# A change to a kernel

A Trainium2 kernel in raw Bass. Each change is traced through the code before it is run; then its result is given, and at the end why.

## The inputs

From the reference program:

~~~python
kernel_name = 'mk_decoder_postln_d1_seqx_r8_62f7e4'
~~~

The reference program's inputs, by name, type and shape:

~~~text
x: float32 [32, 128, 128]
ctx_1024: float32 [32, 128, 128]
mask_BxS2_ik1: int32 [32, 128]
L0_attn_ln1_g: float32 [128]
L0_attn_ln1_b: float32 [128]
L0_attn_ln2_g: float32 [128]
L0_attn_ln2_b: float32 [128]
L0_attn_ln3_g: float32 [128]
L0_attn_ln3_b: float32 [128]
L0_attn_w_pot: float32 [128, 2]
L0_attn_b_pot: float32 [2]
L0_attn_w_bk: float32 [2, 128]
L0_attn_b_bk: float32 [128]
L0_attn_w_qkv: float32 [128, 1536]
L0_attn_b_qkv: float32 [1536]
L0_attn_w_out: float32 [512, 128]
L0_attn_b_out: float32 [128]
L0_attn_w_ff1: float32 [128, 512]
L0_attn_b_ff1: float32 [512]
L0_attn_w_ff2: float32 [512, 128]
L0_attn_b_ff2: float32 [128]
L0_xattn_Wq: float32 [128, 128]
L0_xattn_bq: float32 [128]
L0_xattn_Wk: float32 [128, 128]
L0_xattn_bk: float32 [128]
L0_xattn_Wv: float32 [128, 128]
L0_xattn_bv: float32 [128]
L0_xattn_Wo: float32 [128, 128]
L0_xattn_bo: float32 [128]
L0_ffn_Wr: float32 [8, 128]
L0_ffn_W1: float32 [8, 512, 128]
L0_ffn_b1: float32 [8, 512]
L0_ffn_W2: float32 [8, 128, 512]
L0_ffn_b2: float32 [8, 128]
~~~

## The kernel

This version passes the check below. Parts that the changes do not touch are left out, as marked.

~~~python
from contextlib import ExitStack
import numpy as np
import concourse.bass as bass
from concourse import mybir
F32 = mybir.dt.float32
BF16 = mybir.dt.bfloat16
U32 = mybir.dt.uint32
F32R = mybir.dt.float32r
I32 = mybir.dt.int32
ALU = mybir.AluOpType
ACT = mybir.ActivationFunctionType
AX = mybir.AxisListType
P = 128
SEQS = 32
T = 4
G = SEQS // T
GT = T * P
HEADS, HD = 8, 64
PAIRS = HEADS // 2
XH, XD = 16, 8
XC = XH // 4
FF = 512
FC = FF // P
EXP = 8
# ... lines 25 to 30 stand in the diff
MASKED = -100.0
CL = 8
# ... lines 33 to 61 left out
def bass_decoder(nc, A):
    ctx = ExitStack()
    with ctx:
        def sb(name, shape, dt=F32):
            return ctx.enter_context(nc.sbuf_tensor(name, shape, dt))
        def sem(name):
            return ctx.enter_context(nc.semaphore(name))
# ... lines 69 to 73 left out
        after = sb("after", [P, P])
# ... lines 75 to 79 left out
        mask_i = sb("mask_i", [P, GT], I32)
        mask_b = sb("mask_b", [P, GT], BF16)
# ... lines 82 to 89 left out
        w_bk_bc = sb("w_bk_bc", [P, 2, P])
        b_bk_bc = sb("b_bk_bc", [P, P])
# ... lines 92 to 98 stand in the diff
        w_ff1 = sb("w_ff1", [P, FF])
        b_ff1, bg_ff1 = sb("b_ff1", [P, FC]), sb("bg_ff1", [P, FC])
# ... lines 101 to 110 left out
        w1_t = sb("w1_t", [P, EXP, FF + FC])
# ... lines 112 to 114 left out
        iota_t = sb("iota_t", [1, TILES])
        counts = sb("counts", [P, EXP])
# ... lines 117 to 125 stand in the diff
        n_tiles_i = sb("n_tiles_i", [P, EXP], I32)
        n_tiles = sb("n_tiles", [P, EXP])
# ... lines 128 to 130 left out
        tab_f = sb("tab_f", [1, 2, TILES])
        tab = sb("tab", [1, 2, TILES], I32)
# ... lines 133 to 135 left out
        vpad = sb("vpad", [P, T, XH, 32])
        negmax = [sb(f"negmax{n}", [P, 4, 32]) for n in range(2)]
# ... lines 138 to 144 stand in the diff
        zpot_row = sb("zpot_row", [2, SEQS * P])
        zpot_seq = sb("zpot_seq", [2 * SEQS, P])
# ... lines 147 to 169 left out
        frac = sb("frac", [2 * SEQS, 2, P])
        neg_id = sb("neg_id", [SEQS, SEQS])
# ... lines 172 to 177 stand in the diff
        xqT = sb("xqT", [P, GT])
        x1 = sb("x1", [P, T, P])
# ... lines 180 to 184 left out
        xnT = sb("xnT", [P, GT])
# ... lines 186 to 189 left out
        qT, kT = sb("qT", [P, PAIRS, GT]), sb("kT", [P, PAIRS, GT])
# ... lines 191 to 195 left out
        at = [mix[:, 1, n * GT * 2:(n + 1) * GT * 2].rearrange("p (r a n) -> p r a n", r=2, a=PAIRS)
              for n in range(2)]
        hebT = [sb(f"hebT{n}", [P, PAIRS, P]) for n in range(2)]
        hT = sb("hT", [P, FC, GT])
        ctxT = sb("ctxT", [P, GT])
        xa = sb("xa", [P, T, P])
        xab = sb("xab", [P, T, P])
        high, low = sb("high", [P, GT], F32R), sb("low", [P, GT], F32R)
        qr, kr = sb("qr", [P, XC, GT], F32R), sb("kr", [P, XC, GT], F32R)
        qm = [sb(f"qm{n}", [P, XC, P], F32R) for n in range(2)]
        cT = [sb(f"cT{n}", [P, XC, P]) for n in range(2)]
# ... lines 207 to 213 stand in the diff
        top_f = sb("top_f", [P, T, TOPK])
        onehot = sb("onehot", [P, T, TOPK, EXP], BF16)
# ... lines 216 to 220 left out
        picked = sb("picked", [P, T, TOPK, EXP])
        slot_f = sb("slot_f", [P, T, TOPK])
        slot_u = sb("slot_u", [P, T, TOPK], U32)
        xt = [xn[:, n, :] for n in range(UNROLL)]
        xtT = [xnT[:, n * P:(n + 1) * P] for n in range(2)]
        w1c = [qT[:, :, :].rearrange("p a n -> p (a n)")[:, n * (FF + FC):(n + 1) * (FF + FC)]
# ... lines 227 to 233 stand in the diff
            "p (t k n) -> p t k n", t=T, k=TOPK) for m in range(4)]
        acc = [x1, x1b, xbk, cumg]
# ... lines 236 to 239 left out
        out_tiles = [x2, xb]
# ... lines 241 to 250 left out
        pool_const = sem("pool_const")
# ... lines 252 to 272 left out
        xn_ready = sem("xn_ready")
# ... lines 274 to 276 left out
        negmax_ready = sem("negmax_ready")
        rsum_ready = sem("rsum_ready")
# ... lines 279 to 288 stand in the diff
        x_in = [sem(f"x_in{n}") for n in range(UNROLL)]
        home_in = [sem(f"home_in{n}") for n in range(2 * UNROLL)]
# ... lines 291 to 300 left out
        dve_held, pool_held, sp_held, act_held = (
            sem("dve_held"), sem("pool_held"), sem("sp_held"), sem("act_held"))
# ... lines 303 to 311 stand in the diff
        def take(pe, g, name):
# ... lines 313 to 315 left out
        def filled(eng, g, name):
            b = BANK[name]
            eng.wait_ge(full[b], nth(g, name) + 1)
            return bank[b]
        def drained(eng, g, name):
            eng.wait_ge(free[BANK[name]], nth(g, name) + 2)
        def settled(eng, g, name):
            b = BANK[name]
            eng.wait_ge(free[b], g * PER_GROUP[b] + (FIRST[b] + 1))
        def pad(eng, experts):
            for e in experts:
# ... lines 327 to 333 stand in the diff
        PRE_LOADS = [
            (w_pot[:, :], A["w_pot"]), (b_pot[:, :], A["b_pot"]),
            (ln1_g[:, :], A["ln1_g"]), (ln1_b[:, :], A["ln1_b"]), (ident[:, :], A["ident"]),
            (antid[:, :], A["antid"]), (fold_id[:, :], A["fold_id"]),
        ]
        LOADS = [
            (tri[:, :], A["tri"]), (after[:, :], A["after"]), (future[:, :], A["future"]),
            (pos_only[:, :], A["pos_only"]),
            (ln2_g[:, :], A["ln2_g"]), (ln2_b[:, :], A["ln2_b"]),
            (ln3_g[:, :], A["ln3_g"]), (ln3_b[:, :], A["ln3_b"]),
            (w_bk_bc[:, 0, :], A["w_bk"][0:1, :].broadcast_to([P, P])),
            (w_bk_bc[:, 1, :], A["w_bk"][1:2, :].broadcast_to([P, P])),
            (b_bk_bc[:, :], A["b_bk"].broadcast_to([P, P])),
            (w_qkv[:, :], A["w_qkv"]), (b_qk[:, :], A["b_qk"]), (b_v_row[:, :], A["b_v"]),
            (w_out[:, :, :], A["w_out"]), (b_out_bc[:, :], A["b_out"].broadcast_to([P, P])),
            (w_ff1[:, :], A["w_ff1"]), (b_ff1[:, :], A["b_ff1"]), (w_ff2[:, :, :], A["w_ff2"]),
            (b_ff2_bc[:, :], A["b_ff2"].broadcast_to([P, P])),
            (wq_t[:, :], A["wq_t"]), (wk_t[:, :], A["wk_t"]),
            (bq_col[:, :], A["bq"]), (bk_col[:, :], A["bk"]),
            (q_ones[:, :], A["q_ones"]), (k_ones[:, :], A["k_ones"]),
            (place[:, :, :], A["place"]),
# ... lines 355 to 362 stand in the diff
            (w1_t[:, :, :], A["w1_t"]), (w2_t[:, :, :, :], A["w2_t"]),
            (b2_bc[:, :, :], A["b2"].unsqueeze(0).broadcast_to([P, EXP, P])),
        ]
        @block.sync
        def _(sp):
            for dst, src in PRE_LOADS:
                sp.dma_start(dst, src).then_inc(pre_loaded, 16)
            for q in range(4):
                part = slice(q * 2 * GT, (q + 1) * 2 * GT)
                sp.dma_start(xT_all[:, part], A["xT"][:, part]).then_inc(xT_loaded[q], 16)
            for q in range(4):
                sp.dma_start(x_all[:, 8 * q:8 * q + 8, :],
# ... lines 375 to 382 stand in the diff
            sp.wait_ge(green_ready, 1)
            sp.dma_start(ctxT[:, :], A["ctxT"][:, 0:GT]).then_inc(ctx_loaded, 16)
            load_mask(0)
            with sp.Fori(0, G - 1) as g:
# ... lines 387 to 401 stand in the diff
            pad(sp, range(0, EXP, 2))
            sp.wait_ge(table_ready, 1)
            rows = [row_of(n) for n in range(UNROLL)]
            sp.wait_ge(padded, 16 * EXP)
            sp.wait_ge(scattered, 16 * SEQS * TOPK)
# ... lines 407 to 421 stand in the diff
                row = row_of(n)
                row_in(n, n, row)
                home_of(n, row, None)
            with sp.Fori(0, TILES // (2 * UNROLL) - 1) as i:
                for n in range(2 * UNROLL):
                    j = i * (2 * UNROLL) + (2 * UNROLL + n)
                    row = row_of(j)
                    row_in(j, n, row)
                    home_of(n, row, i * 32 + (16 + 16 * (n // UNROLL)))
            for n in range(UNROLL):
                sp.wait_ge(y_out[n], 16 * (TILES // UNROLL))
            both = ys[0:SEQS * P * TOPK, :].rearrange("(s p k) n -> p s (k n)", p=P, k=TOPK)
            def rows_back(g, n):
                sp.wait_ge(combined, g * T + T)
                sp.sem_inc(sp_held, 1)
                sp.dma_start(two_rows[n].rearrange("p t k n -> p t (k n)"), both[:, bass.ds(g * T, T), :]
                             ).then_inc(y_back[n], 16)
            def store(g, n):
                sp.wait_ge(outc_ready, g + 1 + 4)
                sp.sem_inc(sp_held, 1)
                sp.dma_start(A["out"][:, bass.ds(g * T, T), :], out_tiles[n][:, :, :]).then_inc(stored[n], 16)
# ... lines 443 to 453 left out
        def _(act):
            for n in range(G):
                act.wait_ge(zrow_mm, n + 1)
                nc.scalar.activation(zpot_row[:, n * GT:(n + 1) * GT], bank[n % 2][0:2, :],
                                     ACT.Copy).then_inc(zrow_copied, 1)
# ... lines 459 to 474 left out
            def drain(g, name, dst, func=ACT.Copy, bias=None, scale=1.0, src=None):
# ... lines 476 to 505 left out
            with act.Fori(0, G) as g:
# ... lines 507 to 523 left out
                for t in range(T):
                    for i in range(4):
                        drain(g, f"st{t}i{i}", pT[t % 2][:, i, :, :].rearrange("p c n -> p (c n)"), ACT.Exp)
                    drain(g, f"xpv{t}", cT[t % 2][:, :, :].rearrange("p c n -> p (c n)"))
                    if t < 2:
# ... lines 529 to 534 stand in the diff
            act.wait_ge(ends_ready, 1)
            pad(act, range(1, EXP, 2))
            act.sem_inc(gelu_done, 2)
            def gelu(j, n):
                act.wait_ge(h_mm, j + 1 + 2)
                act.wait_ge(y_mm, j + 1)
                for c in range(FC):
                    ins = nc.scalar.activation(hx[n][:, c, :], bank[2 + n][:, c * P:(c + 1) * P], ACT.Gelu,
                                               bias=w1c[n][:, FF + c:FF + c + 1])
                ins.then_inc(gelu_done, 1)
            in_turn = 6 * UNROLL
            with act.Fori(0, TILES // in_turn) as i:
                for n in range(in_turn):
                    gelu(i * in_turn + n, n % 2)
            def first_part(g, m, turns):
# ... lines 550 to 552 left out
                act.sem_inc(act_held, 1)
                for t in range(T):
                    ins = nc.scalar.activation(part[n][:, t, :], two_rows[m][:, t, 0, :], ACT.Copy,
                                               scale=gate_all[:, bass.ds(g * T + t, 1), 0])
# ... lines 557 to 576 left out
        def _(pool):
            nc.gpsimd.memset(ones[:, :], 1.0).then_inc(pool_const, 1)
            nc.gpsimd.memset(mean_w[:, :], 1.0 / P).then_inc(pool_const, 1)
            nc.gpsimd.memset(minus_half[:, :], -0.5).then_inc(pool_const, 1)
# ... lines 581 to 592 stand in the diff
            nc.gpsimd.memset(vpad[:, :, :, XD:XD + 1], 1.0).then_inc(pool_const, 1)
            pool.wait_ge(mv1_ready, 1)
# ... lines 595 to 605 left out
            nc.gpsimd.tensor_copy(place_r[:, :, :], place[:, :, :]).then_inc(folded, 1)
# ... lines 607 to 613 left out
            pool.sem_inc(pool_held, 1)
            nc.gpsimd.tensor_scalar(w_qkv[:, :], w_qkv[:, :], ln2_g[:, 0:1], None, ALU.mult).then_inc(folded, 1)
            nc.gpsimd.tensor_scalar(w_ff1[:, :], w_ff1[:, :], ln3_g[:, 0:1], None, ALU.mult).then_inc(folded, 1)
# ... lines 617 to 623 stand in the diff
                pool.sem_inc(pool_held, 1)
                nc.gpsimd.tensor_scalar(vare[:, t:t + 1], mv[:, t, 1:2], EPS, None, ALU.add
# ... lines 626 to 629 left out
            def first_sums(k):
                nc.gpsimd.tensor_tensor(
                    xbk[:, :, :], x_all[:, bass.ds(k * T, T), :],
                    b_bk_bc[:, :].unsqueeze(1).broadcast_to([P, T, P]), ALU.add).then_inc(xbk_ready, 1)
                nc.gpsimd.tensor_tensor(
                    cumg[:, :, :], gamma[:, bass.ds(k * T, T)].unsqueeze(2).broadcast_to([P, T, P]),
                    tri[:, :].unsqueeze(1).broadcast_to([P, T, P]), ALU.mult).then_inc(cumg_ready, 1)
            def masks(k):
                pool.wait_ge(mask_loaded, k * 16 + 16)
                pool.sem_inc(pool_held, 1)
                nc.gpsimd.tensor_copy(mask_b[:, :], mask_i[:, :]).then_inc(maskb_ready, 1)
            def residuals(k):
                nc.gpsimd.tensor_tensor(
                    x1b[:, :, :], x1[:, :, :],
                    b_out_bc[:, :].unsqueeze(1).broadcast_to([P, T, P]), ALU.add).then_inc(x1b_ready, 1)
                nc.gpsimd.tensor_tensor(
                    xf[:, :, :], x_all[:, bass.ds(k * T, T), :],
                    b_ff2_bc[:, :].unsqueeze(1).broadcast_to([P, T, P]), ALU.add).then_inc(xf_ready, 1)
            first_sums(0)
            masks(0)
# ... lines 650 to 661 stand in the diff
                first_sums(g + 1)
                pool.wait_ge(xf_ready, g + 1)
# ... lines 664 to 668 left out
                    ln_scale(g, LNA, t)
                pool.wait_ge(xn_ready, ln_nth(g, LNA, T - 1) + 1)
# ... lines 671 to 677 stand in the diff
                for t in range(T):
                    ln_scale(g, LNB, t)
# ... lines 680 to 704 stand in the diff
                    results_out(i * (2 * UNROLL) + n, n, i * 16 + 16)
            def first_sum(g, m):
# ... lines 707 to 709 left out
                pool.sem_inc(pool_held, 1)
                nc.gpsimd.tensor_tensor(acc[m][:, :, :], part[n][:, :, :], x_all[:, bass.ds(g * T, T), :],
                                        ALU.add).then_inc(sum0_ready, 1)
            def last_scale(g, m):
                pool.wait_ge(mvc_ready, g * T + T)
                pool.sem_inc(pool_held, 1)
# ... lines 716 to 724 left out
                pool.sem_inc(pool_held, 1)
                nc.gpsimd.tensor_scalar(shiftc[m][:, :], shiftc[m][:, :], -1.0, None, ALU.mult
                                        ).then_inc(rstdc_ready, 1)
            pool.sem_inc(sum0_ready, 2)
            pool.sem_inc(outc_ready, 4)
# ... lines 730 to 738 left out
        @block.vector
        def _(dve):
# ... lines 741 to 747 stand in the diff
                                    ).then_inc(lnb_ready, 1)
            dve.wait_ge(wmean_mm, 1)
# ... lines 750 to 764 left out
            nc.vector.tensor_tensor(
                zpot[:, :, :], bank[4][:, 0:2 * SEQS].rearrange("p (a s) -> p a s", a=2),
                rstd1[:, :].unsqueeze(1).broadcast_to([P, 2, SEQS]), ALU.mult).then_inc(zlink, 1)
# ... lines 768 to 791 left out
            rows = 2 * SEQS
            link(nc.vector.tensor_copy(d_row[:, :, :].rearrange("p a n -> p (a n)"), bank[5][0:rows, 0:2 * P]))
# ... lines 794 to 797 left out
            for j in range(CL):
                y1 = Y[:, j + 1, :, :, :]
                side(nc.vector.tensor_tensor(
                    Ya[:, :, :, :].rearrange("p a b c -> p (a b) c"), y1.rearrange("p a b c -> p (a b) c"),
                    dre[:, :, j].unsqueeze(1).broadcast_to([rows, 4, CN]), ALU.mult))
                link(nc.vector.tensor_tensor(
                    Yb[:, :, :, :], y1[:, :, ::-1, :],
                    dim[:, :, :, j].unsqueeze(1).broadcast_to([rows, 2, 2, CN]), ALU.mult))
# ... lines 806 to 817 left out
            link(nc.vector.tensor_tensor(Cs[:, :, :], Cf, crec[:, :].unsqueeze(2).broadcast_to([rows, CN, 16]),
                                         ALU.mult))
            for c in range(CN - 1):
                link(nc.vector.tensor_tensor(
                    Sp[:, :, :], Cs[:, c, :].rearrange("p (o n) -> p o n", o=4),
                    S[:, c, :].unsqueeze(1).broadcast_to([rows, 4, 4]), ALU.mult))
# ... lines 824 to 830 left out
            for Sx, Zx, Px in ((Sa, Z, Pr), (Sb, Zb, Pi)):
                link(nc.vector.tensor_tensor(
                    Zx[:, :, :, :].rearrange("p j n c -> p j (n c)"), Yf,
                    Sx[:, :, :, :].rearrange("p a b c -> p (a b c)").unsqueeze(1).broadcast_to(
                        [rows, CL + 1, 4 * CN]), ALU.mult))
# ... lines 836 to 875 left out
            def ln_stats(g, stage, t, src):
                dve.wait_ge(sum_ready, ln_nth(g, stage, t) + 1)
                nc.vector.bn_stats(stats[:, t, :], src).then_inc(bn_ready, 1)
            def ln_moments(g, stage, t):
                dve.wait_ge(bn_ready, ln_nth(g, stage, t) + 1)
                dve.sem_inc(dve_held, 1)
                nc.vector.bn_aggr(mv[:, t, :], stats[:, t, :]).then_inc(mv_ready, 1)
            def ln_apply(g, stage, t, src, dst):
                dve.wait_ge(rstd_ready, ln_nth(g, stage, t) + 1)
                nc.vector.tensor_scalar(dst, src, mv[:, t, 0:1], rstd[:, t:t + 1], ALU.subtract,
                                        ALU.mult).then_inc(xn_ready, 1)
# ... lines 887 to 937 left out
            dve.sem_inc(xb_free, 1)
# ... lines 939 to 946 left out
            with dve.Fori(0, G) as g:
                def heb_sum(t):
# ... lines 949 to 954 left out
                    dve.sem_inc(sum_ready, 1)
# ... lines 956 to 971 left out
                def residual_stats(stage, name, t, src):
                    drained(dve, g, name)
                    dve.sem_inc(sum_ready, 1)
# ... lines 975 to 982 left out
                def maxima(t):
# ... lines 984 to 991 left out
                    nc.vector.tensor_tensor(
                        qm[t % 2][:, :, :], b[:, 0:P].unsqueeze(1).broadcast_to([P, XC, P]),
                        qr[:, :, t * P:(t + 1) * P].bitcast(F32), ALU.add).then_inc(free[BANK[f"mT{t}"]], 1)
                def normalise(t):
# ... lines 996 to 999 left out
                    nc.vector.tensor_tensor(
                        cx[:, t, :, :], heads[:, :, 0:XD],
                        rsum[:, t, :].unsqueeze(2).broadcast_to([P, XH, XD]), ALU.mult
# ... lines 1003 to 1016 left out
                for t in range(T + 2):
                    if t < T:
                        residual(f"xo{t}", x2[:, t, :], xab[:, t, :])
                    if 0 <= t - 1 < T:
                        residual_stats(LNB, f"xo{t - 1}", t - 1, x2[:, t - 1, :])
# ... lines 1022 to 1027 stand in the diff
                decayed(g, 0)
                b = filled(dve, g, "rl")
# ... lines 1030 to 1032 left out
                dve.sem_inc(dve_held, 1)
# ... lines 1034 to 1037 left out
                dve.sem_inc(dve_held, 1)
# ... lines 1039 to 1044 left out
                nc.vector.tensor_copy(top_f[:, :, :], top_i[:, :, 0:TOPK]).then_inc(route_link, 1)
                dve.wait_ge(route_link, g * 6 + 3)
                nc.vector.tensor_tensor(
                    onehot[:, :, :, :].rearrange("p t k e -> p (t k) e"),
                    iota_e[:, :].unsqueeze(1).broadcast_to([P, T * TOPK, EXP]),
                    top_f[:, :, :].rearrange("p t k -> p (t k)").unsqueeze(2).broadcast_to(
                        [P, T * TOPK, EXP]), ALU.is_equal).then_inc(route_link, 1)
# ... lines 1052 to 1058 left out
                nc.vector.reciprocal(gate_all[:, bass.ds(g * T, T), 0], wsum[:, :])
                nc.vector.reciprocal(wrec[:, :], wsum[:, :]).then_inc(route_link, 1)
                dve.wait_ge(route_link, g * 6 + 6)
                nc.vector.tensor_tensor(gate_all[:, bass.ds(g * T, T), 1], ratio[:, :], wrec[:, :], ALU.mult)
                keys_low(g, g + 1)
                b = filled(dve, g, "rank")
                nc.vector.tensor_tensor(
                    places[:, :, :], b[:, 0:T * EXP].rearrange("p (t e) -> p t e", t=T),
                    counts[:, :].unsqueeze(1).broadcast_to([P, T, EXP]), ALU.add).then_inc(places_ready, 1)
# ... lines 1068 to 1070 left out
                for k in range(TOPK):
                    ins = nc.vector.tensor_tensor(picked[:, :, k, :], onehot[:, :, k, :], places[:, :, :],
                                                  ALU.mult)
                ins.then_inc(places_ready, 1)
                dve.wait_ge(places_ready, g * 3 + 2)
# ... lines 1076 to 1082 stand in the diff
                tl[0] += 1
                ins.then_inc(table_link, 1)
# ... lines 1085 to 1092 left out
            tlink(nc.vector.tensor_scalar(step_rows[:, :], n_tiles[:, :], -float(P), float(REGION), ALU.mult,
# ... lines 1094 to 1098 left out
            tlink(nc.vector.tensor_tensor(
                begun, iota_t[:, :].unsqueeze(1).broadcast_to([1, EXP - 1, TILES]),
                starts[:, 1:EXP].unsqueeze(2).broadcast_to([1, EXP - 1, TILES]), ALU.is_ge))
            tlink(nc.vector.tensor_tensor(
                begun_w, begun,
                step_rows[0:1, 0:EXP - 1].unsqueeze(2).broadcast_to([1, EXP - 1, TILES]), ALU.mult))
# ... lines 1105 to 1111 left out
            dve.sem_inc(turned_copied, 2)
            dve.sem_inc(y_added, 2)
            dve.sem_inc(combined, 4 * T)
            for n in range(2):
                dve.sem_inc(stored[n], 1)
# ... lines 1117 to 1120 left out
            def weights(j, n):
                e = dve.value_load(tab[0:1, 0, bass.ds(j, 1)], min_val=0, max_val=EXP - 1)
                dve.wait_ge(gelu_done, j + 1)
                nc.vector.tensor_copy(w1c[n], w1_t[:, bass.ds(e, 1), :].rearrange("p a n -> p (a n)")
                                      ).then_inc(w1_in, 1)
            def results(j, i, n):
                e = dve.value_load(tab[0:1, 0, bass.ds(j, 1)], min_val=0, max_val=EXP - 1)
# ... lines 1128 to 1130 left out
                nc.vector.tensor_tensor(ysb[n], bank[4 + n % 2][:, 0:P],
                                        b2_bc[:, bass.ds(e, 1), :].rearrange("p a n -> p (a n)"), ALU.add
# ... lines 1133 to 1143 left out
            with dve.Fori(0, TILES // UNROLL - 2) as i:
# ... lines 1145 to 1148 left out
            for n in range(UNROLL):
                j = TILES - UNROLL + n
                if j + 2 < TILES:
                    turned_rows(j + 2, n % 2)
                    weights(j + 2, n % 2)
                results(j, TILES // UNROLL - 2, n)
            def combine(g, m):
                n = m % 2
                dve.wait_ge(sum0_ready, g + 1 + 2)
                for t in range(T):
                    nc.vector.scalar_tensor_tensor(
                        out=acc[m][:, t, :], in0=two_rows[m][:, t, 1, :],
                        scalar=gate_all[:, bass.ds(g * T + t, 1), 1],
# ... lines 1162 to 1165 left out
                for t in range(T):
                    dve.wait_ge(bnc_ready, g * T + t + 1)
                    dve.sem_inc(dve_held, 1)
# ... lines 1169 to 1171 left out
                    combine(i * 4 + m, m)
        @block.tensor
# ... lines 1174 to 1180 stand in the diff
            mm(bank[3][:, 0:2], lnb_cols[:, 0, :], w_pot[:, :], start=True, stop=False)
            mm(bank[3][:, 0:2], ones[0:1, :], b_pot[:, :], start=False, stop=True).then_inc(potbias_mm, 1)
            pe.wait_ge(wpotc_ready, 1)
            for n in range(G):
# ... lines 1185 to 1188 left out
                mm(bank[n % 2][0:2, :], w_potc[:, :], xT_all[:, n * GT:(n + 1) * GT], start=True,
# ... lines 1190 to 1204 left out
            mm(bank[2][:, :], lnb_cols[:, 1, :], w_qkv[:, 2 * FF:3 * FF], start=True, stop=False)
            mm(bank[2][:, :], ones[0:1, :], b_v_row[:, :], start=False, stop=True).then_inc(bias_mm, 1)
# ... lines 1207 to 1219 left out
            for b in range(NB):
                pe.sem_inc(free[b], 1)
# ... lines 1222 to 1225 left out
            def spin(b, n, first=0):
                for _ in range(n):
                    mm(b[:, tile(first).start:], ident_b[:, :],
                       future_b[:, :].unsqueeze(1).broadcast_to([P, T - first, P]), start=True, stop=True)
            def turn(g, name, stage, src, spins=(0, 0, 0, 0)):
                b = take(pe, g, name)
                for t in range(T):
                    spin(b, spins[t], t)
                    pe.wait_ge(xn_ready, ln_nth(g, stage, t) + 1)
# ... lines 1235 to 1257 left out
            def keys(g, p):
                wide(g, f"k{p}", w_qkv[:, FF + p * P:FF + (p + 1) * P], xqT[:, :])
            def values(g, t):
                wide(g, f"v{t}", xqT[:, tile(t)], w_qkv[:, 2 * FF:3 * FF])
# ... lines 1262 to 1266 left out
            def scores(g, t):
# ... lines 1268 to 1270 left out
                for p in range(PAIRS):
                    for r in range(2):
                        rows = slice(HD * r, HD * r + HD)
                        ins = mm(halves[r][:, tile(p)], kT[rows, p, tile(t)], qT[rows, p, tile(t)],
# ... lines 1275 to 1312 left out
            with pe.Fori(0, G) as g:
# ... lines 1314 to 1364 left out
                def max_scores(t):
# ... lines 1366 to 1373 left out
                    for c in range(XC):
                        for i in range(4):
                            rows = slice(32 * i, 32 * i + 32)
# ... lines 1377 to 1387 left out
                def key_scores(t):
                    drained(pe, g, f"mT{t}")
                    b = [take(pe, g, f"st{t}i{i}") for i in range(4)]
                    for c in range(XC):
                        for i in range(4):
                            rows = slice(32 * i, 32 * i + 32)
# ... lines 1394 to 1454 left out
                for t in range(T - 1):
                    later = T - 1 - t
                    mm(b[:, (t + 1) * EXP:T * EXP], ones_b[:, :],
                       chosen[:, t, :].unsqueeze(1).broadcast_to([P, later, EXP]), start=False, stop=True,
                       skip_group_check=True)
                for t in range(T):
                    ins = mm(b[:, T * EXP:T * EXP + EXP], ones_b[:, :], chosen[:, t, :], start=(t == 0),
# ... lines 1462 to 1468 left out
            pe.sem_inc(turned, UNROLL)
            pe.sem_inc(h_mm, 2)
            pe.sem_inc(y_mm, 2)
            def turn_rows(j, i, n):
                pe.wait_ge(x_in[n], i * 16 + 16)
                pe.wait_ge(turned_copied, j + 1)
                nc.tensor.transpose(bank[n % 2][:, 0:P], xt[n], ident[:, :]).then_inc(turned, 1)
# ... lines 1476 to 1483 left out
            def outputs(j, n):
                e = pe.value_load(tab[0:1, 0, bass.ds(j, 1)], min_val=0, max_val=EXP - 1)
                pe.wait_ge(gelu_done, j + 1 + 2)
                pe.wait_ge(y_added, j + 1)
                for c in range(FC):
                    ins = mm(bank[4 + n % 2][:, 0:P], hx[n % 2][:, c, :],
                             w2_t[:, bass.ds(e, 1), c, :].rearrange("p a n -> p (a n)"), start=(c == 0),
# ... lines 1491 to 1495 left out
            with pe.Fori(0, TILES // UNROLL - 1) as i:
# ... lines 1497 to 1501 left out
            for n in range(UNROLL):
                j = TILES - UNROLL + n
                if j + 2 < TILES:
                    turn_rows(j + 2, (j + 2) // UNROLL, (j + 2) % UNROLL)
                if j + 1 < TILES:
                    hidden(j + 1, n + 1)
                outputs(j, n)
def host_layout(inp):
    f = {k: np.asarray(v) for k, v in inp.items()}
    i128 = np.arange(P)
    c = np.ascontiguousarray
    head, d = np.divmod(np.arange(32), XD)
    place = np.zeros((XC, 32, 4, 4, 32), np.float32)
    for which, copies in enumerate(((0, 1), (2,), (0, 2), (1,))):
        for n in copies:
            place[:, np.arange(32), which, head, n * XD + d] = 1.0
    row_one = np.zeros((4, 32, XC), np.float32)
    row_one[:, 24, :] = 1.0
    k_one = np.zeros((4, 32, XC), np.float32)
    for n in range(XC):
        k_one[:, 28 + n, n] = 1.0
    pos = np.zeros((P, 4, 32), np.float32)
    pos[:, :, 24] = MASKED
    b = f["L0_attn_b_qkv"]
    return {
        "x": c(f["x"].transpose(1, 0, 2)), "xT": c(f["x"].reshape(SEQS * P, P).T),
        "ctxT": c(f["ctx_1024"].reshape(SEQS * P, P).T), "mask": c(f["mask_BxS2_ik1"].reshape(1, -1)),
        "w_pot": f["L0_attn_w_pot"], "b_pot": f["L0_attn_b_pot"].reshape(1, 2),
        "ln1_g": f["L0_attn_ln1_g"].reshape(P, 1), "ln1_b": f["L0_attn_ln1_b"].reshape(P, 1),
        "ln2_g": f["L0_attn_ln2_g"].reshape(P, 1), "ln2_b": f["L0_attn_ln2_b"].reshape(P, 1),
        "ln3_g": f["L0_attn_ln3_g"].reshape(P, 1), "ln3_b": f["L0_attn_ln3_b"].reshape(P, 1),
        "ident": np.eye(P, dtype=np.float32), "antid": c(np.eye(P, dtype=np.float32)[::-1]),
        "tri": (i128[:, None] <= i128[None, :]).astype(np.float32),
        "after": (i128[:, None] > i128[None, :]).astype(np.float32),
        "future": (i128[None, :] < i128[:, None]).astype(np.float32) * np.float32(FAR),
        "pos_only": pos.reshape(P, P), "place": place.reshape(P, 4, P),
        "fold_id": c(np.tile(np.eye(SEQS, dtype=np.float32), (2, 1))),
        "w_bk": f["L0_attn_w_bk"], "b_bk": f["L0_attn_b_bk"].reshape(1, P),
        "w_qkv": f["L0_attn_w_qkv"], "b_qk": c(b[:2 * FF].reshape(2 * PAIRS, P).T),
        "b_v": c(b[2 * FF:].reshape(1, FF)),
        "w_out": c(f["L0_attn_w_out"].reshape(PAIRS, P, P).transpose(1, 0, 2)),
        "b_out": f["L0_attn_b_out"].reshape(1, P),
        "w_ff1": f["L0_attn_w_ff1"], "b_ff1": c(f["L0_attn_b_ff1"].reshape(FC, P).T),
        "w_ff2": c(f["L0_attn_w_ff2"].reshape(FC, P, P).transpose(1, 0, 2)),
        "b_ff2": f["L0_attn_b_ff2"].reshape(1, P),
        "wq_t": c(f["L0_xattn_Wq"].T), "wk_t": c(f["L0_xattn_Wk"].T),
        "bq": f["L0_xattn_bq"].reshape(P, 1), "bk": f["L0_xattn_bk"].reshape(P, 1),
        "q_ones": row_one.reshape(P, XC), "k_ones": k_one.reshape(P, XC),
        "wv_t": c(f["L0_xattn_Wv"].T), "wo_t": c(f["L0_xattn_Wo"].T),
        "bv": f["L0_xattn_bv"].reshape(P, 1), "bo": f["L0_xattn_bo"].reshape(1, P),
        "wr_t": c(f["L0_ffn_Wr"].T),
        "w1_t": c(np.concatenate([f["L0_ffn_W1"].transpose(2, 0, 1),
                                  f["L0_ffn_b1"].reshape(EXP, FC, P).transpose(2, 0, 1)], axis=2)),
        "w2_t": c(f["L0_ffn_W2"].reshape(EXP, P, FC, P).transpose(3, 0, 2, 1)),
# ... lines 1556 to 1563 stand in the diff
def kernel(**inputs):
    import concourse.bacc as bacc
    from concourse.bass_utils import run_bass_kernel_spmd
    arrays = {"in_" + k: np.ascontiguousarray(v) for k, v in host_layout(inputs).items()}
    nc = bacc.Bacc("TRN2", target_bir_lowering=False, num_devices=1)
    A = {k[3:]: nc.dram_tensor(k, v.shape, mybir.dt.from_np(v.dtype), kind="ExternalInput").ap()
         for k, v in arrays.items()}
    A["out"] = nc.dram_tensor("out", (P, SEQS, P), F32, kind="ExternalOutput").ap()
    bass_decoder(nc, A)
    r = run_bass_kernel_spmd(nc, [arrays], core_ids=[0])
    return np.ascontiguousarray(r.results[0]["out"].transpose(1, 0, 2))
~~~

## The check

Each version is built for the chip and then run in the instruction-level simulator with its race detector on. The run must end, and the outputs must be finite and agree with the reference within bounds. A version can fail by a data race, a semaphore race, a deadlock, NaN or inf, wrong values, a read of memory that it has not written, or a refusal by the build. The simulator fills memory that was never written with NaN and refuses most reads of bytes that still belong to an earlier tile. The race detector takes semaphore waits and drains, with what follows from them, as order. Queue order serves between TensorE's matmuls and transposes, except in the row-tile case below; on another engine it does not order a compute instruction's write after an earlier compute instruction's read, whatever the distance. It also counts as data races, when nothing orders them, two engines on one PSUM bank and 32-partition quadrant, reads included; two matmuls from different row tiles of one tiling mode into one bank and quadrant; and two Pool instructions in which different Q7 cores both read or both write the same 16 partitions, the cores being counted from each operand's start partition. A wait on an engine's compute instruction covers its earlier compute instructions. Most reads of SBUF or PSUM bytes last written under another tensor's name are refused, padding included.

## Change 1, to the kernel above

~~~diff
--- before.py
+++ after.py
@@ -25,6 +25,7 @@
 TOPK = 2
 TILES = SEQS * TOPK + EXP
 UNROLL = 4
+RW = P + 4
 REGION = (SEQS + TILES - SEQS * TOPK + 1) * P
 ETA, DT, GAMMA_FLOOR, EPS = 0.1, 0.01, 0.1, 1e-5
 XSCALE = XD ** -0.5
@@ -92,7 +93,6 @@
         w_qkv = sb("w_qkv", [P, 3 * HEADS * HD])
         b_qk = sb("b_qk", [P, 2 * PAIRS])
         bg_qk = sb("bg_qk", [P, 2 * PAIRS])
-        b_v_row = sb("b_v_row", [1, FF])
         bg_v = sb("bg_v", [P, FF])
         w_out = sb("w_out", [P, PAIRS, P])
         b_out_bc = sb("b_out_bc", [P, P])
@@ -117,9 +117,8 @@
         slot_base = sb("slot_base", [P, EXP])
         tri_b = sb("tri_b", [P, P], BF16)
         ones_b = sb("ones_b", [P, P], BF16)
-        zeros = sb("zeros", [P, P])
+        pad_rows = sb("pad_rows", [P, RW])
         home_all = sb("home_all", [P, SEQS, TOPK], U32)
-        home_now = sb("home_now", [P, T, TOPK], U32)
         gate_all = sb("gate_all", [P, SEQS, TOPK])
         n_rows = sb("n_rows", [P, EXP])
         n_rows_i = sb("n_rows_i", [P, EXP], I32)
@@ -138,7 +137,6 @@
         group_ctx, ctx = ctx, ctx.enter_context(ExitStack())
         xT_all = sb("xT_all", [P, SEQS * P])
         future = sb("future", [P, P])
-        place = sb("place", [P, 4, P])
         st1 = sb("st1", [P, SEQS, 6])
         mv1 = sb("mv1", [P, SEQS, 2])
         rstd1 = sb("rstd1", [P, SEQS])
@@ -172,6 +170,7 @@
         fold_id = sb("fold_id", [2 * SEQS, SEQS])
         den = sb("den", [P, 2, SEQS])
         ga, gb = sb("ga", [P, SEQS]), sb("gb", [P, SEQS])
+        place, b_v_row = sb("place", [P, 4, P]), sb("b_v_row", [1, FF])
         ctx.close()
         ctx = group_ctx
         xbk = sb("xbk", [P, T, P])
@@ -207,7 +206,8 @@
         rsum = sb("rsum", [P, T, XH])
         cx = sb("cx", [P, T, XH, XD])
         cxT = sb("cxT", [P, GT])
-        xb = sb("xb", [P, T, P])
+        xb_rows = [sb(f"xb_rows{k}", [P, T, RW]) for k in range(TOPK)]
+        xb = xb_rows[0][:, :, 0:P]
         top8 = sb("top8", [P, T, 8])
         lg = sb("lg", [P, T, EXP])
         top_i = sb("top_i", [P, T, 8], U32)
@@ -227,7 +227,7 @@
                for n in range(2)]
         hx = [hT[:, :, n * P:(n + 1) * P] for n in range(2)]
         ysb = [xa[:, n, :] for n in range(UNROLL)]
-        home = sb("home", [P, 2 * UNROLL], U32)
+        home = sb("home", [P, 2 * UNROLL, RW - P])
         begun, begun_w = (kT[0:1, n, 0:(EXP - 1) * TILES].rearrange("p (e j) -> p e j", e=EXP - 1)
                           for n in range(2))
         two_rows = [mix[:, m // 2, m % 2 * 2 * GT:(m % 2 + 1) * 2 * GT].rearrange(
@@ -279,10 +279,7 @@
         below_ready, ratio_ready, route_link = sem("below_ready"), sem("ratio_ready"), sem("route_link")
         places_ready = sem("places_ready")
         chosen_ready, slot_ready = sem("chosen_ready"), sem("slot_ready")
-        xkept = sem("xkept")
-        home_free = sem("home_free")
-        spare_filled, home_copied, home_scattered = (
-            sem("spare_filled"), sem("home_copied"), sem("home_scattered"))
+        xkept, xb_copied = sem("xkept"), sem("xb_copied")
         scattered, xb_free = sem("scattered"), sem("xb_free")
         table_link, table_ready = sem("table_link"), sem("table_ready")
         padded, ends_ready = sem("padded"), sem("ends_ready")
@@ -303,9 +300,8 @@
         part_ready, sum0_ready = sem("part_ready"), sem("sum0_ready")
         LN3, LN2, LNA, LNB = range(4)
         NLN = 4 * T
-        xs = nc.dram_tensor("expert_in", (EXP * REGION, P), F32, kind="Internal").ap()
-        homes = nc.dram_tensor("expert_home", (EXP * REGION + GT * TOPK, 1), U32, kind="Internal").ap()
-        ys = nc.dram_tensor("expert_out", (SEQS * P * TOPK + EXP * REGION, P), F32, kind="Internal").ap()
+        xs = nc.dram_tensor("expert_in", (EXP * REGION, RW), F32, kind="Internal").ap()
+        ys = nc.dram_tensor("expert_out", (SEQS * P * TOPK + P, P), F32, kind="Internal").ap()
         def nth(g, name):
             b = BANK[name]
             return NTH_FIRST[name] if g is None else g * PER_GROUP[b] + (FIRST[b] + NTH[name])
@@ -327,7 +323,7 @@
                 n_pad = 1 if e < EXP - 1 else TILES - SEQS * TOPK + 1
                 end = eng.value_load(ends_i[0:1, e:e + 1], min_val=e * REGION, max_val=e * REGION + SEQS * P)
                 eng.dma_start(xs[bass.ds(end, n_pad * P), :].rearrange("(a p) n -> p a n", p=P),
-                              zeros[:, :].unsqueeze(1).broadcast_to([P, n_pad, P])).then_inc(padded, 16)
+                              pad_rows[:, :].unsqueeze(1).broadcast_to([P, n_pad, RW])).then_inc(padded, 16)
         def ln_nth(g, stage, t):
             return t if g is None else g * NLN + (T + stage * T + t)
         block = ctx.enter_context(nc.Block())
@@ -355,8 +351,7 @@
             (wv_t[:, :], A["wv_t"]), (wo_t[:, :], A["wo_t"]), (bv_col[:, :], A["bv"]),
             (bo_row[:, :], A["bo"]), (wr_t[:, :], A["wr_t"]),
             (iota_e[:, :], A["iota_e"].broadcast_to([P, EXP])), (iota_t[:, :], A["iota_t"]),
-            (home_all[:, :, :], A["home"]), (home_now[:, :, :], A["home"][:, 0:T, :]),
-            (slot_u[:, :, :], A["no_slot"]),
+            (home_all[:, :, :], A["home"]), (pad_rows[:, :].bitcast(U32), A["pad_rows"]),
             (slot_base[:, :], A["slot_base"].broadcast_to([P, EXP])),
         ]
         EXPERT_LOADS = [
@@ -375,8 +370,6 @@
                              A["x"][:, 8 * q:8 * q + 8, :]).then_inc(x_loaded[q], 16)
             for dst, src in LOADS:
                 sp.dma_start(dst, src).then_inc(weights_loaded, 16)
-            sp.dma_start(homes[0:EXP * REGION, :].rearrange("(p n) a -> p (n a)", p=P), A["spare"].rearrange("(p n) a -> p (n a)", p=P)
-                         ).then_inc(spare_filled, 16)
             def load_mask(at):
                 sp.dma_start(mask_i[0:P:32, :], A["mask"][:, bass.ds(at, GT)].broadcast_to([4, GT])
                              ).then_inc(mask_loaded, 16)
@@ -387,15 +380,11 @@
                 filled(sp, g, "cv")
                 sp.dma_start(ctxT[:, :], A["ctxT"][:, bass.ds(g * GT + GT, GT)]).then_inc(ctx_loaded, 16)
                 load_mask(g * GT + GT)
-                sp.wait_ge(home_scattered, g * (16 * T * TOPK) + 16 * T * TOPK)
-                sp.sem_inc(home_free, 1)
                 sp.wait_ge(scattered, g * (16 * T * TOPK) + 16 * T * TOPK)
                 sp.sem_inc(xb_free, 1)
             filled(sp, G - 1, "cv")
             sp.dma_start(ctxT[:, :], A["ctxT"][:, 0:GT]).then_inc(ctx_loaded, 16)
             load_mask(0)
-            sp.wait_ge(home_scattered, 16 * SEQS * TOPK)
-            sp.sem_inc(home_free, 1)
             def row_of(j):
                 return sp.value_load(tab[0:1, 1, bass.ds(j, 1)], min_val=0, max_val=EXP * REGION - P)
             sp.wait_ge(ends_ready, 1)
@@ -407,15 +396,14 @@
             def row_in(j, n, row):
                 sp.wait_ge(turned, j + 1)
                 sp.sem_inc(sp_held, 1)
-                sp.dma_start(xt[n % UNROLL], xs[bass.ds(row, P), :]).then_inc(x_in[n % UNROLL], 16)
+                sp.dma_start(xt[n % UNROLL], xs[bass.ds(row, P), 0:P]).then_inc(x_in[n % UNROLL], 16)
             def home_of(n, row, pace):
                 if pace is not None:
                     sp.wait_ge(y_out[n % UNROLL], pace)
                     sp.sem_inc(sp_held, 1)
-                sp.dma_start(home[:, n:n + 1], homes[bass.ds(row, P), :]).then_inc(home_in[n], 16)
+                sp.dma_start(home[:, n, :], xs[bass.ds(row, P), P:RW]).then_inc(home_in[n], 16)
             for n in range(UNROLL):
                 row_in(n, n, rows[n])
-            sp.wait_ge(home_scattered, 16 * (SEQS + T) * TOPK)
             for n in range(UNROLL):
                 home_of(n, rows[n], None)
             for n in range(UNROLL, 2 * UNROLL):
@@ -529,6 +517,8 @@
                         queries(g, 2 + t)
                 drain(g, "cxT", cxT[:, :])
                 drain(g, "xbT", xnT[:, :])
+                act.wait_ge(xn_ready, ln_nth(g, LNB, T - 1) + 1)
+                nc.scalar.activation(xb_rows[1][:, :, 0:P], xb[:, :, :], ACT.Copy).then_inc(xb_copied, 1)
                 act.wait_ge(below_ready, g + 1)
                 nc.scalar.activation(ratio[:, :], below[:, :], ACT.Exp).then_inc(ratio_ready, 1)
                 keys_high(g, g + 1)
@@ -581,12 +571,11 @@
             nc.gpsimd.memset(Y[:, 0:2, :, :, :], 0.0).then_inc(pool_const, 1)
             nc.gpsimd.memset(S[:, 0, :], 0.0).then_inc(pool_const, 1)
             nc.gpsimd.memset(vpad[:, :, :, :], 0.0).then_inc(pool_const, 1)
-            nc.gpsimd.memset(zeros[:, :], 0.0).then_inc(pool_const, 1)
             nc.gpsimd.memset(ones_b[:, :], 1.0).then_inc(pool_const, 1)
             for n in range(2):
                 nc.gpsimd.memset(negmax[n][:, :, :], 0.0).then_inc(pool_const, 1)
             nc.gpsimd.memset(mask_i[:, :], 0).then_inc(pool_const, 1)
-            pool.wait_ge(pool_const, 11)
+            pool.wait_ge(pool_const, 10)
             nc.gpsimd.memset(Y[:, 0, 0, 0, :], 1.0).then_inc(pool_const, 1)
             nc.gpsimd.memset(Y[:, 1, 1, 0, :], 1.0).then_inc(pool_const, 1)
             nc.gpsimd.memset(S[:, 0, 2:3], 1.0).then_inc(pool_const, 1)
@@ -617,7 +606,6 @@
             pool.wait_ge(green_ready, 1)
             for q in range(4):
                 pool.wait_ge(x_loaded[q], 16)
-            pool.wait_ge(spare_filled, 16)
             def ln_scale(g, stage, t):
                 n = ln_nth(g, stage, t)
                 pool.wait_ge(mv_ready, n + 1)
@@ -650,12 +638,6 @@
             for t in range(T):
                 ln_scale(None, LN2, t)
             residuals(0)
-            def homes_out():
-                for t in range(T):
-                    for k in range(TOPK):
-                        nc.gpsimd.indirect_dma_start(
-                            homes[:, :], bass.IndirectOffsetOnAxis(ap=slot_u[:, t, k:k + 1], axis=0),
-                            home_now[:, t, k:k + 1], None).then_inc(home_scattered, 16)
             with pool.Fori(0, G) as g:
                 for t in range(T):
                     ln_scale(g, LN3, t)
@@ -671,7 +653,6 @@
                 nc.gpsimd.tensor_tensor(
                     xab[:, :, :], xa[:, :, :],
                     bo_bc[:, :].unsqueeze(1).broadcast_to([P, T, P]), ALU.add).then_inc(xab_ready, 1)
-                homes_out()
                 filled(pool, g, "cv")
                 masks(g + 1)
                 residuals(g + 1)
@@ -680,25 +661,22 @@
                 pool.wait_ge(xn_ready, ln_nth(g, LNB, T - 1) + 1)
                 pool.sem_inc(pool_held, 1)
                 nc.gpsimd.tensor_copy(x_all[:, bass.ds(g * T, T), :], xb[:, :, :]).then_inc(xkept, 1)
-                pool.wait_ge(home_free, g + 1)
+                pool.wait_ge(slot_ready, g + 1)
+                pool.wait_ge(xb_copied, g + 1)
                 pool.sem_inc(pool_held, 1)
-                nc.gpsimd.tensor_copy(home_now[:, :, :], home_all[:, bass.ds(g * T, T), :]
-                                      ).then_inc(home_copied, 1)
-                pool.wait_ge(slot_ready, g + 1)
-                pool.wait_ge(home_copied, g + 1)
-                pool.sem_inc(pool_held, 1)
-                for t in range(T):
-                    for k in range(TOPK):
-                        nc.gpsimd.indirect_dma_start(
-                            xs[:, :], bass.IndirectOffsetOnAxis(ap=slot_u[:, t, k:k + 1], axis=0),
-                            xb[:, t, :], None).then_inc(scattered, 16)
-            homes_out()
+                for t in range(T):
+                    nc.gpsimd.indirect_dma_start(
+                        xs[:, :], bass.IndirectOffsetOnAxis(ap=slot_u[:, t, 0:1], axis=0),
+                        xb_rows[0][:, t, :], None).then_inc(scattered, 16)
+                    nc.gpsimd.indirect_dma_start(
+                        xs[:, :], bass.IndirectOffsetOnAxis(ap=slot_u[:, t, 1:2], axis=0),
+                        xb_rows[1][:, t, :], None).then_inc(scattered, 16)
             def results_out(j, n, first):
                 pool.wait_ge(y_added, j + 1 + 2)
                 pool.wait_ge(home_in[n], first)
                 pool.sem_inc(pool_held, 1)
                 nc.gpsimd.indirect_dma_start(
-                    ys[:, :], bass.IndirectOffsetOnAxis(ap=home[:, n:n + 1], axis=0),
+                    ys[:, :], bass.IndirectOffsetOnAxis(ap=home[:, n, 0:1].bitcast(U32), axis=0),
                     ysb[n % UNROLL], None).then_inc(y_out[n % UNROLL], 16)
             with pool.Fori(0, TILES // (2 * UNROLL)) as i:
                 for n in range(2 * UNROLL):
@@ -741,7 +719,7 @@
             nc.vector.memset(gamma[:, SEQS:], 0.0).then_inc(scan_link, 1)
             nc.vector.memset(green[:, :, SEQS:], 0.0).then_inc(scan_link, 1)
             dve.wait_ge(pre_loaded, 16 * len(PRE_LOADS))
-            dve.wait_ge(pool_const, 15)
+            dve.wait_ge(pool_const, 14)
             nc.vector.tensor_scalar(w_potg[:, :], w_pot[:, :], ln1_g[:, 0:1], None, ALU.mult
                                     ).then_inc(wpotg_ready, 1)
             nc.vector.tensor_scalar(lnb_cols[:, 0, :], ones[:, :], ln1_b[:, 0:1], None, ALU.mult
@@ -1022,6 +1000,9 @@
                     if 0 <= t - 2 < T:
                         ln_moments(g, LNB, t - 2)
                 dve.wait_ge(xb_free, g + 1)
+                for k in range(TOPK):
+                    nc.vector.tensor_copy(xb_rows[k][:, :, P:P + 1].bitcast(U32),
+                                          home_all[:, bass.ds(g * T, T), k:k + 1])
                 for t in range(T):
                     ln_apply(g, LNB, t, x2[:, t, :], xb[:, t, :])
                 values(g, 3)
@@ -1076,7 +1057,7 @@
                 nc.vector.tensor_reduce(slot_f[:, :, :], picked[:, :, :, :], AX.X, ALU.add
                                         ).then_inc(places_ready, 1)
                 dve.wait_ge(places_ready, g * 3 + 3)
-                dve.wait_ge(home_free, g + 1)
+                dve.wait_ge(xb_free, g + 1)
                 nc.vector.tensor_copy(slot_u[:, :, :], slot_f[:, :, :]).then_inc(slot_ready, 1)
             tl = [0]
             def tlink(ins):
@@ -1174,7 +1155,7 @@
         def _(pe):
             mm = nc.tensor.matmul
             pe.wait_ge(pre_loaded, 16 * len(PRE_LOADS))
-            pe.wait_ge(pool_const, 15)
+            pe.wait_ge(pool_const, 14)
             pe.wait_ge(wpotg_ready, 1)
             mm(bank[2][:, 0:2], mean_w[:, :], w_potg[:, :], start=True, stop=True).then_inc(wmean_mm, 1)
             pe.wait_ge(lnb_ready, 1)
@@ -1556,8 +1537,9 @@
         "b2": f["L0_ffn_b2"],
         "iota_e": np.arange(EXP, dtype=np.float32).reshape(1, EXP),
         "home": c(np.arange(SEQS * P * TOPK, dtype=np.uint32).reshape(SEQS, P, TOPK).transpose(1, 0, 2)),
-        "no_slot": c(np.arange(P * T * TOPK, dtype=np.uint32).reshape(P, T, TOPK) + EXP * REGION),
-        "spare": (np.arange(EXP * REGION, dtype=np.uint32) + SEQS * P * TOPK).reshape(EXP * REGION, 1),
+        "pad_rows": c(np.concatenate([np.zeros((P, P), np.uint32),
+                                      (np.arange(P, dtype=np.uint32) + SEQS * P * TOPK)[:, None],
+                                      np.zeros((P, RW - P - 1), np.uint32)], axis=1)),
         "iota_t": np.arange(TILES, dtype=np.float32).reshape(1, TILES),
         "slot_base": (np.arange(EXP, dtype=np.float32) * REGION - 1).reshape(1, EXP),
     }
~~~

### Trace

1. The hunks in order.
- `RW = P + 4` = 132.
- `b_v_row` and `place` move from their old places to the end of the inner `ExitStack` scope.
- `zeros` [128,128] becomes `pad_rows` [128,132]; `home_now` goes.
- `xb` becomes the view `xb_rows[0][:, :, 0:P]` of two new tensors [128,4,132].
- `home` becomes fp32 [128,8,4].
- Semaphores `home_free`, `spare_filled`, `home_copied`, `home_scattered` go; `xb_copied` is new.
- `xs` rows widen to 132; `homes` goes; `ys` has 8192+128 rows.
- `pad` writes `pad_rows`, 132 wide.
- `LOADS`: `home_now` and `slot_u` loads go, `pad_rows` load is added.
- SP: the spare fill and the `home_scattered`/`home_free` lines go; `row_in` reads `xs[.., 0:P]`, `home_of` reads `xs[.., P:RW]`.
- ACT: a new copy `xb` to `xb_rows[1][:, :, 0:P]`, incrementing `xb_copied`.
- Pool: one memset fewer, `pool_const` 11 to 10; `homes_out` goes; the scatter reads `xb_rows[k][:, t, :]`; `results_out` takes offsets from `home[:, n, 0:1]`.
- DVE and PE: `pool_const` 15 to 14; DVE copies `home_all` into column `P`; the `slot_u` write waits on `xb_free`.
- Host: `pad_rows` replaces `no_slot` and `spare`.

2. Who writes each byte of `xb_rows` before the scatter reads it? A row is 132 fp32 = 528 bytes, columns 0 to 131. The printed writers per group:
- `ln_apply(g, LNB, t, x2[:, t, :], xb[:, t, :])` writes columns 0 to 127 of `xb_rows[0]`.
- `nc.scalar.activation(xb_rows[1][:, :, 0:P], xb[:, :, :], ACT.Copy)` writes columns 0 to 127 of `xb_rows[1]`.
- `nc.vector.tensor_copy(xb_rows[k][:, :, P:P + 1].bitcast(U32), ...)` writes column 128 only, bytes 512 to 515.

The reader is `indirect_dma_start(xs[:, :], ..., xb_rows[0][:, t, :], None)`, whose source is the whole row, columns 0 to 131. Columns 129, 130 and 131, bytes 516 to 527 of each row, have no writer in the list.

3. Can a line elsewhere cover those 12 bytes? `xb_rows` is a new name, so every direct use stands in the diff: the declaration, the view, the ACT copy, the DVE copy and the two scatters. No memset of it is added; the Pool memset list only shrinks. Lines left out can reach the tensor only through `xb`, also in `out_tiles = [x2, xb]`, and that view ends at column 127. `xb_rows[1]` has no alias at all. `LOADS` has no entry for either tensor. So at g = 0, t = 0, the first scatter reads 128 partitions × 12 bytes never written under this name.

The tensors are declared after `ctx.close()` freed the inner scope (`xT_all` alone is 16 KiB per partition). The tail bytes are therefore either fresh memory or bytes last written under an inner tensor's name. The check refuses most reads of bytes last written under another name, padding included, and lists a read of unwritten memory as a failure. If the bytes passed as NaN fill, they would travel to `xs[.., 129:132]` and `home[:, n, 1:4]`, which no output uses. The read happens on every schedule.

4. What comes before that scatter? Counts first. The first batch of Pool memsets is `ones`, `mean_w`, `minus_half`, `Y`, `S`, `vpad`, `ones_b`, two `negmax`, `mask_i` = 10, matching `wait_ge(pool_const, 10)`. Four more follow, 14, matching DVE and PE. `LOADS` loses three entries to two, one fewer in total; the waits on `weights_loaded` are left out and the diff does not touch them.

5. The move of `place` and `b_v_row`. `place` was already in the inner scope and only shifts its address. `b_v_row` joins it, so group tensors may now reuse its 2 KiB. It is loaded in `LOADS` and read by `mm(bank[2][:, :], ones[0:1, :], b_v_row[:, :], ...).then_inc(bias_mm, 1)`. The printed early writers of group tensors, the `ctxT` load and Pool's `first_sums(0)`, stand after `wait_ge(green_ready, 1)`. Whether `green_ready` follows `bias_mm` and the `place_r` copy is decided in lines left out. A race here stays possible but unshown.

6. Order of the new writes against the scatter, g = 0. DVE starts with `dve.sem_inc(xb_free, 1)`, so `wait_ge(xb_free, 1)` passes. The two column-128 copies carry no increment. The four `ln_apply` follow on DVE, each with `.then_inc(xn_ready, 1)`. Pool waits `xn_ready >= ln_nth(0, LNB, 3) + 1` = 4 + 12 + 3 + 1 = 20, and a wait on an engine's compute instruction covers its earlier compute instructions, so both copies are covered. ACT waits for the same 20 before its copy, and Pool waits `xb_copied >= 1`. These writes are ordered before the scatter.

7. Reuse at g = 1, 4 and 7. The scatter adds 8 × 16 = 128 per group; SP waits `scattered >= g*128 + 128`, then raises `xb_free`, for g = 0 to 6, so `xb_free` reaches 8 with the initial increment. DVE at g = 4 waits for 5, meaning `scattered >= 512`, all scatters of groups 0 to 3. ACT's write at g = 4 waits `xn_ready >= 84`, raised by `ln_apply` after that DVE wait, so it follows the scatter that read `xb_rows[1]`. ACT's read of `xb` at g = 3 precedes the scatter through `xb_copied >= 4`, hence precedes the g = 4 `ln_apply`. The `slot_u` write waits on the same `xb_free` value; at g = 7 that is 8, the final count. No race or hang arises.

8. Removed waits. `pool.wait_ge(spare_filled, 16)` guarded only `homes`. The last `sp.wait_ge(home_scattered, ...)` guarded `home_of`, which now reads `xs` after `wait_ge(padded, 128)` and `wait_ge(scattered, 1024)`. The dropped `slot_u` preload served only the first `homes_out()`; the scatter waits `slot_ready >= g + 1`.

9. Operands. Both sides of the column copy are uint32 [128,4,1], the destination at byte 512 of a 528-byte row, 4-aligned; values reach 8191, below 2^24. DMA sides match in dtype: fp32 for `home` and `xs`, uint32 for the `pad_rows` load. SBUF growth is about 2.3 KiB per partition against 2 KiB moved inward; the total cannot be formed.

10. Later places. Pad rows carry homes 8192 + p, the last 8319, inside the 8320 rows of `ys`. Different tiles j now scatter their pad rows to the same 128 rows. `results_out` for j and j+1 waits only on `y_added` and `home_in`, so two such DMA writes may be unordered. That is a possible race, but it lies in the expert phase, after all eight groups.

11. Weighing. The read of columns 129 to 131 of `xb_rows` by the first scatter of group 0 is certain on every schedule and follows from printed lines alone. The `b_v_row` reuse could come earlier but rests on unseen lines. The shared pad rows of `ys` come later. The forecast is a refused read of unwritten or foreign bytes at the first scatter.

Verdict before the run: it reads memory that it has not written, or goes out of bounds (chance of passing: 7 in 100).

### Result

The version read memory that it had not written, or went out of bounds.

~~~text
RuntimeError: Attempt to read data for sbuf tensor xb_rows0 (id: 161) accessed memory that's partially uninitialized
~~~

## Trying a fix

Steps 2 and 3 found this fault: `xb_rows0` in the message is the tensor behind `xb_rows[0]`, whose columns 129 to 131 have no writer. A repair must fill them, and those of `xb_rows[1]`, before the scatter; the DVE loop after `xb_free` is already ordered.

~~~diff
--- before.py
+++ after.py
@@ -1004,4 +1004,5 @@
                     nc.vector.tensor_copy(xb_rows[k][:, :, P:P + 1].bitcast(U32),
                                           home_all[:, bass.ds(g * T, T), k:k + 1])
+                    nc.vector.memset(xb_rows[k][:, :, P + 1:RW], 0.0)
                 for t in range(T):
                     ln_apply(g, LNB, t, x2[:, t, :], xb[:, t, :])
~~~

Each group now writes all 132 columns of both tensors. The memsets precede the `ln_apply` instructions whose `xn_ready` Pool awaits, and follow `xb_free`, so the scatter is ordered on both sides; no count or space changes. Two risks remain: unordered `results_out` writes to the shared padding rows of `ys` may be reported as a race, and the reuse of `b_v_row` rests on left-out lines. Both hold the chance near even. Chance of passing: 57 in 100.

The patched version failed with a data race.

~~~text
RaceCondition: Single-core race (core 0)
WRITE(expert_out) without proper synchronization with prior op WRITE(expert_out) that updates y_out3 to 272, but this WRITE only waited on y_out3 >= 256. Both are SDMA packets (numbered per (queue, engine) ring, over the whole run, in the order their producers registered them): prior is packet #131 on SWDGE queue 0 (qPoolDynamic) engine 0; current is packet #132 on SWDGE queue 0 (qPoolDynamic) engine 0: same ring (engine 0), but no packet from #131 up to (not including) #132 carries DMB or WB, and a bit on the later packet itself orders nothing before it. Remedy: DMB or WB on the earlier packe [cut]
[cut]
~~~

### A second try, on top of the first

The first cause was right and its fault is gone; a second one that it hid now shows. The message, cut after its remedy, names two writes of `expert_out`, which is `ys`. Count 272 = 16 × 17 on `y_out3` belongs to tile j = 4 × 16 + 3 = 67; the later write had waited only for 256, tile 63. By the change, every pad row carries a home 8192 + p from the one `pad_rows`, and `ys` has only P spare rows, so pad rows of different tiles hit the same rows. `results_out` waits for `y_added` and `home_in`, not for the previous scatter, and writes on one ring are unordered. A repair can order successive scatters. Waiting for the previous tile's `y_out` does so for every pair and keeps the small `ys`.

~~~diff
--- before.py
+++ after.py
@@ -672,7 +672,8 @@
                         xs[:, :], bass.IndirectOffsetOnAxis(ap=slot_u[:, t, 1:2], axis=0),
                         xb_rows[1][:, t, :], None).then_inc(scattered, 16)
-            def results_out(j, n, first):
+            def results_out(j, n, first, before):
                 pool.wait_ge(y_added, j + 1 + 2)
                 pool.wait_ge(home_in[n], first)
+                pool.wait_ge(y_out[(n - 1) % UNROLL], before)
                 pool.sem_inc(pool_held, 1)
                 nc.gpsimd.indirect_dma_start(
@@ -681,5 +682,6 @@
             with pool.Fori(0, TILES // (2 * UNROLL)) as i:
                 for n in range(2 * UNROLL):
-                    results_out(i * (2 * UNROLL) + n, n, i * 16 + 16)
+                    results_out(i * (2 * UNROLL) + n, n, i * 16 + 16,
+                                i * 32 + 16 * ((n - 1) // UNROLL + 1))
             def first_sum(g, m):
                 n = m % 2
~~~

For n = 4, i = 8 the wait is on `y_out[3]` for 256 + 16 = 272, the missing count. For n = 0 it is i * 32, so tile 0 waits for 0. Each scatter waits for its predecessor, and the chain orders all 72; the next increment of a waited semaphore is issued later on Pool, so no deadlock or semaphore race should arise. The run got far into the expert phase; wrong values or a later race remain possible. Chance of passing: 87 in 100.

The patched version passed the check.

The runs confirm both faults; the patched version was not run on a chip. The `memset` cures the unwritten read. The `y_out` wait removes the race by real order, but more than needed: all 72 scatters are serialised, though only tiles with pad rows share rows of `ys`, so their overlap is given up. The row numbering is the other place to mend: a larger `ys` with distinct pad homes would leave the scatters free. That also needs different homes for different pad blocks, where `pad` now copies the one `pad_rows` to all of them.

## Why change 1 failed

The rule of the first fault comes from the check: an SBUF source of a DMA must be written throughout under its own name. Before the change `xb` was [P, T, P], and the four `ln_apply` wrote all of it. By the code, only the checker objects (chip not run): the bytes travel by DMA to `xs` and `home[:, n, 1:4]`, and only `home[:, n, 0:1]` is used.

The second rule is that two DMA writes to the same bytes need to be ordered by completion, here by the `y_out` wait; one ring does not order a write after an earlier write, and sharing a queue does not order its DMA engines against each other. Before the change, `spare` gave each of the first `EXP * REGION` rows of `homes` its own row in `ys`, and `homes_out` then put each token's own home in its slot, so scatters of different tiles never met and needed no such wait. The shared rows begin at 8192, while `both` ends there, so no output reads what these writes leave. As far as the printed lines show, the order that the last patch adds therefore satisfies the check and changes no output.

The trace in hindsight. Steps 2 and 3 decided the first fault, and step 10 named the second as a possible race; the first try's run reached it and reported it. One figure in step 9 is slightly high: the growth is 2176 + 16 + 96 - 32 = 2256 bytes, 2.2 KiB rather than 2.3.

The first result settles step 3's open choice as far as the message goes: the bytes were reported as uninitialized and refused at the read, not passed on as NaN. Step 5 rested on left-out lines for `b_v_row` and `place`; the patched version keeps that placement and passed, so the checker finds no race there. Step 4's `weights_loaded` waits and step 9's space total were also unseen; the patched version built and ran to its end with both unchanged.

To carry over. When a row is widened to carry extra fields and a DMA reads the whole row, list the writer of every column under the tensor's own name, alignment padding included. When rows that were distinct become shared, even rows whose contents nobody reads, look for the wait between the writes that now meet there: either keep the rows distinct or order the writes by completion.
